# A change to a kernel

A Trainium2 kernel in raw Bass. Each change is traced through the code before it is run; then its result is given, and at the end why.

## The inputs

The reference program's inputs, by name, type and shape:

~~~text
L0_attn_x: float32 [32, 256, 128]
L0_attn_Wq: float32 [128, 128]
L0_attn_bq: float32 [128]
L0_attn_Wk: float32 [128, 128]
L0_attn_bk: float32 [128]
L0_attn_Wv: float32 [128, 128]
L0_attn_bv: float32 [128]
L0_attn_Wo: float32 [128, 128]
L0_attn_bo: float32 [128]
L0_attn_g: float32 [16]
L0_attn_Wg1: float32 [64, 128]
L0_attn_bg1: float32 [64]
L0_attn_Wg2: float32 [16, 64]
L0_attn_bg2: float32 [16]
L0_ffn_gate_w: float32 [128, 4]
L0_ffn_gate_b: float32 [4]
L0_ffn_dp_w1: float32 [128, 64]
L0_ffn_dp_b1: float32 [64]
L0_ffn_dp_w2: float32 [64, 1]
L0_ffn_dp_b2: float32 [1]
L0_ffn_ew1: float32 [4, 128, 256]
L0_ffn_eb1: float32 [4, 256]
L0_ffn_ew2: float32 [4, 256, 128]
L0_ffn_eb2: float32 [4, 128]
L0_c: float32 [32, 128]
L0_wmod: float32 [128, 768]
L1_attn_Wq: float32 [128, 128]
L1_attn_Wkv: float32 [128, 256]
L1_attn_Wo: float32 [128, 128]
L1_ffn_Wg: float32 [128, 8]
L1_ffn_bg: float32 [8]
L1_ffn_W1: float32 [8, 128, 512]
L1_ffn_b1: float32 [8, 512]
L1_ffn_W2: float32 [8, 512, 128]
L1_ffn_b2: float32 [8, 128]
L1_c: float32 [32, 128]
L1_wmod: float32 [128, 768]
~~~

## The kernel

This version passes the check below. Parts that the changes do not touch are left out, as marked.

~~~python
from contextlib import ExitStack
import concourse.bass as bass
from concourse import mybir
F32 = mybir.dt.float32
F16 = mybir.dt.float16
BF16 = mybir.dt.bfloat16
I32 = mybir.dt.int32
ALU = mybir.AluOpType
ACT = mybir.ActivationFunctionType
AX = mybir.AxisListType
B, T, D = 32, 256, 128
P = 128
TT = T // P
NT = B * TT
H, DH = 16, 8
HG = 4
NJ = H // HG
HID = 64
# ... lines 19 to 24 left out
SCALE = DH ** -0.5
# ... lines 26 to 28 left out
WSCALE = 16.0
CH = 8
BLK = 512
ROWS_E = B * T
NBLK = 2 * B * T // BLK + E1 - 1
RW = D + 4
# ... lines 35 to 39 left out
SA, CA, GA, SB, CB, GB = range(6)
NX = [HID, E0 + HID, 0, E1]
def program(nc, a, out):
    ctx = ExitStack()
    with ctx:
        def sb(name, shape, dt=F32):
            return ctx.enter_context(nc.sbuf_tensor(name, shape, dt))
# ... lines 47 to 50 left out
        x_sb = sb("x_sb", [P, NT, D])
        hTr = sb("hT", [P, NT * RW])
        hT = hTr[:, 0:NT * P]
# ... lines 54 to 56 left out
        modT = [sb(f"modT{l}", [P, 6, B]) for l in range(2)]
        wqkv = [sb(f"wqkv{l}", [P, 3 * D]) for l in range(2)]
        wo = [sb(f"wo{l}", [P, D]) for l in range(2)]
        bqkv = sb("bqkv", [P, 3 * D])
# ... lines 61 to 67 stand in the diff
        bg2 = sb("bg2", [B, H])
        gst = sb("gst", [B, H])
        shared = sb("shared", [P, 2 * E1 * F1 * P])
        w16 = [sb("w16_0", [P, 2 * E0 * F0 * P])[:].bitcast(F16).rearrange("p (w r n) -> p w r n", w=2, r=2),
               shared[:].bitcast(F16).rearrange("p (w r n) -> p w r n", w=2, r=2)]
# ... lines 73 to 75 left out
        blank = shared[:, 2 * NJ * T:2 * NJ * T + 4 * RW].rearrange("p (n c) -> p n c", c=RW)
        comb3 = [sb("comb3_0", [P, NT, 3, E0], BF16)]
        b2r = sb("b2r", [2, E1 * D], F16)
# ... lines 79 to 84 left out
        offi = sb("offi", [P, 4], I32)
        bidx = sb("bidx", [P, NBLK], I32)
        bidf = sb("bidf", [P, NBLK])
        slot = sb("slot", [P, NT, 2], I32)
        cpair = sb("cpair", [P, QN, 2])
        seen = sb("seen", [P, E1])
# ... lines 91 to 104 left out
        offg = sb("offg", [P, NBLK, 4])
        gain = sb("gain", [P, 4, 4])
        zdp = sb("zdp", [P, NT, 1])
        gsum = sb("gsum", [HID, B])
        gateG = sb("gateG", [P, B, NJ])
        ident = sb("ident", [P, P])
        ident16 = sb("ident16", [P, P], F16)
        identb = sb("identb", [P, P], BF16)
        ones = sb("ones", [P, 1])
        spare = sb("spare", [P, CH])
        maskQ = sb("maskQ", [P, P], BF16)
        cT = [sb(f"cT{l}", [P, B]) for l in range(2)]
        ce = [sb(f"ce{l}", [P, B]) for l in range(2)]
        pt = sb("pt", [P, 4, 2, 512])
        free = pt[:].rearrange("p a b c -> p (a b c)")
        wmod = [free[:, l * 6 * D:(l + 1) * 6 * D] for l in range(2)]
        graw, gsign, gmag = [free[0:B, 12 * D + n * 4 * D:12 * D + (n + 1) * 4 * D].rearrange(
            "p (n d) -> p n d", n=4) for n in range(3)]
        gl = sb("gl", [B, H])
        gs = sb("gs", [B, H])
        stats = sb("stats", [P, NT, 6])
        mean = sb("mean", [P, NT])
        rstd = sb("rstd", [P, NT])
        away = sb("away", [P, NT])
        dev = sb("dev", [P, NT])
# ... lines 130 to 135 stand in the diff
        rt1 = rt[:].rearrange("p n e -> p (n e)")[:, 0:QN * E1].rearrange("p (n e) -> p n e", e=E1)
        rank1 = rank[:].rearrange("p n e -> p (n e)")[:, 0:QN * E1].rearrange("p (n e) -> p n e", e=E1)
        rm = sb("rm", [P, NT, 1])
        kt = sb("kt", [P, NT, 1])
# ... lines 140 to 146 left out
        ksT = sb("ksT", [P, 2, NJ, T], F16)
        vs = sb("vs", [P, 2, TT, H, 32])
        oT = sb("oT", [P, NJ, T])
# ... lines 150 to 181 left out
        SP = [pb("SP0", [P, 2, 512]), pb("SP1", [P, 2, 512])]
        OP = pb("OP", [P, 2, 512])
        M = pb("M", [P, 2, 512])
        bank = [SP[0][:, 0, :], SP[0][:, 1, :], SP[1][:, 0, :], SP[1][:, 1, :],
# ... lines 186 to 193 left out
        w_in, c_in, mod_in = sem("w_in"), sem("c_in"), sem("mod_in")
# ... lines 195 to 198 left out
        silu_e, silu_r = sem("silu_e"), sem("silu_r")
        mod_mm, mod_cp, g_mm, g_fin = sem("mod_mm"), sem("mod_cp"), sem("g_mm"), sem("g_fin")
# ... lines 201 to 207 stand in the diff
                                "stat3 z3 z3T h3 lo3 lg xin back row")]
        exp_s = [sems("exp", 0, "cT cE hid relu lo row rowE y term acc turn done")]
        rt_s = sems("route", 0, "sel pos posE m2 ex slot count counts table blank blanked rows0 rows1")
        blk_s = sems("blk", 0, "xT xE hid relu lo y yE in0 in1 in2 in3 out0 out1 out2 out3 yin0 yin1 yin2 yin3 sum comb done")
# ... lines 212 to 216 left out
        LOADS = [(wqkv[0], "wqkv0"), (wqkv[1], "wqkv1"), (wo[0], "wo0"), (wo[1], "wo1"),
# ... lines 218 to 223 left out
        COLS = [E0 * F0 * P, E1 * F1 * P]
        CHUNKS = 4
        CHOSEN = [b1_ + 5 for _, b1_ in PARTS_B]
        def part_of(n):
            q = [b0 <= n < b1_ for b0, b1_ in PARTS_B].index(True)
            return q, n - PARTS_B[q][0]
        def sent_rows(q):
            return 16 * 2 * TT * sum(b1_ - b0 for b0, b1_ in PARTS_B[q % 2:q + 1:2])
        def z3_at(n):
# ... lines 233 to 238 stand in the diff
                return shared[:, at:at + COLS[0] // 2]
            return free[:, (c % 2) * COLS[l] // 2:(c % 2 + 1) * COLS[l] // 2]
        def weight_part(l, c, part):
            return w16[l][:, c // 2, part, (c % 2) * COLS[l] // 2:(c % 2 + 1) * COLS[l] // 2]
        @block.sync
        def _(sp):
            def weights(l):
                s = norm_s[1]
                for c in range(CHUNKS):
                    if l and c >= 2:
                        sp.wait_ge(s["wlo"], CHUNKS * l + c - 1)
# ... lines 250 to 256 left out
            for i in range(8):
                sp.dma_start(x_sb[:, i * 8:i * 8 + 8, :], xd[:, i * 8:i * 8 + 8, :]).then_inc(x_in[i], 16)
            weights(0)
            sp.wait_ge(g_fin, 1)
            for n in range(4):
                sp.dma_start(g_dram[n], graw[:, n, :]).then_inc(row_out, 16)
# ... lines 263 to 267 left out
            sp.wait_ge(gl_fin, 1)
            sp.dma_start(gate_dram.rearrange("g b j -> b g j"), gs[:].rearrange("b (g j) -> b g j", g=HG)).then_inc(gate_out, 16)
# ... lines 270 to 295 left out
            def turn(b):
                sp.wait_ge(s["lo"], b + 1)
                if b >= 3:
                    sp.wait_ge(s["score"], CH * (b - 2))
                for w, dst in enumerate((qs3, ks3)):
                    for t in range(TT):
                        sp.dma_start(dst[b % 3][:, :, t * P:(t + 1) * P],
                                     st2[b % 2][:, w, t * H:(t + 1) * H].rearrange("p h f d -> p (h f d)"),
                                     transpose=True).then_inc(s[f"turned{b % 3}"], 16)
# ... lines 305 to 325 left out
            sp.wait_ge(rt_s["table"], 1)
            for k in range(2):
                sp.wait_ge(rt_s[f"rows{k}"], 16 * 2 * TT * sum(b1_ - b0_ for b0_, b1_ in PARTS_B[k::2]))
            k = blk_s
            for g in range(NBLK):
# ... lines 331 to 333 left out
                sp.dma_start(xg[:, g % 4].rearrange("p n c -> p (n c)"),
                             h_dram[bass.ds(row, BLK), :].rearrange("(p g) c -> p (g c)", g=4)).then_inc(k[f"in{g % 4}"], 16)
            for g in range(4):
                sp.wait_ge(k[f"out{g}"], 16 * 4 * len(range(g, NBLK, 4)))
            yd = y_dram[0:DUMP, :].rearrange("(v p n) d -> p v n d", v=2, p=P)
            od = out.rearrange("b (t p) d -> p (b t) d", p=P)
            sp.wait_ge(k["y"], NBLK)
            for c in range(NT // 4):
# ... lines 342 to 345 left out
                if c >= 3:
                    sp.wait_ge(k["done"], c - 2)
                    sp.dma_start(od[:, 4 * (c - 3):4 * (c - 2), :], x_sb[:, 4 * (c - 3):4 * (c - 2), :]).then_inc(y_out, 16)
            for c in range(NT // 4 - 3, NT // 4):
                sp.wait_ge(k["done"], c + 1)
                sp.dma_start(od[:, 4 * c:4 * c + 4, :], x_sb[:, 4 * c:4 * c + 4, :]).then_inc(y_out, 16)
            sp.wait_ge(y_out, 16 * NT // 4)
            phase(sp, 5)
        @block.gpsimd
        def _(pool):
            one_s = ones[:, 0:1].to_broadcast([P, T])
            def weight_low(l):
                s = norm_s[1]
                for c in range(CHUNKS):
                    pool.wait_ge(s["whi"], c + 1)
                    pool.tensor_tensor(weight_part(l, c, 1), stage(l, c), weight_part(l, c, 0),
                                       ALU.subtract).then_inc(s["wlo"], 1)
            pool.memset(ident[:], 0.0)
            pool.memset(maskQ[:], 0.0)
            pool.memset(ones[:], 1.0)
            pool.drain()
            pool.affine_select(out=ident[:], in_=ident[:], compare_op=ALU.not_equal, fill=1.0,
                               base=0, pattern=[[-1, P]], channel_multiplier=1)
            pool.affine_select(out=maskQ[:], in_=maskQ[:], compare_op=ALU.is_ge, fill=NEG,
# ... lines 370 to 381 left out
            pool.iota(toki[:], pattern=[[1, NT]], base=0, channel_multiplier=NT)
            pool.iota(offi[:], pattern=[[1, 4]], base=0, channel_multiplier=4)
            pool.iota(bidx[:], pattern=[[1, NBLK]], base=0, channel_multiplier=0)
            pool.drain()
            pool.affine_select(out=tri[:], in_=tri[:], compare_op=ALU.is_ge, fill=0.0,
                               base=-1, pattern=[[1, P]], channel_multiplier=-1)
            pool.drain().then_inc(rt_s["blank"], 1)
            weight_low(0)
            for v in vsd:
                pool.memset(v, 0.0)
            pool.drain()
            for v in vsd:
                pool.memset(v[:, :, :, DH:DH + 1], 1.0)
            def send(q, n):
                r, (b0, b1_) = rt_s, PARTS_B[q]
# ... lines 397 to 405 left out
            def causal():
# ... lines 407 to 417 left out
                def low(b):
                    pool.wait_ge(s["hi"], b + 1)
                    heads = qkv[:, 0:2].rearrange("p w t (h d) -> p w (t h) d", d=DH)
                    pool.tensor_tensor(st2[b % 2][:, 0, :, 1, :], heads[:, 0], st2[b % 2][:, 0, :, 0, :], ALU.subtract)
                    pool.tensor_tensor(st2[b % 2][:, 1, :, 2, :], heads[:, 1], st2[b % 2][:, 1, :, 0, :],
                                       ALU.subtract).then_inc(s["lo"], 1)
                def place_v(b):
                    if b >= 3:
                        pool.wait_ge(s["pv"], CH * (b - 2))
                    pool.tensor_tensor(vs3[b % 3][:, :, :, 0:DH].rearrange("p t h d -> p (t h) d"),
                                       qkv[:, 2].rearrange("p t (h d) -> p (t h) d", d=DH),
                                       one_s[:, 0:T].rearrange("p (n d) -> p n d", d=DH), ALU.mult).then_inc(s["vs"], 1)
# ... lines 430 to 456 left out
            def spread_y():
                k = blk_s
                for g in range(NBLK):
                    pool.wait_ge(k["yE"], g + 1)
                    for r in range(4):
                        pool.indirect_dma_start(
                            out=y_dram, out_offset=bass.IndirectOffsetOnAxis(ap=dest[:, g % 4, r:r + 1], axis=0),
                            in_=ys[:, g % 4, r, :], in_offset=None).then_inc(k[f"out{g % 4}"], 16)
# ... lines 465 to 479 stand in the diff
                    pool.drain()
                    for k in range(3):
# ... lines 482 to 491 left out
                def lengths(b):
                    pool.wait_ge(s["guess"], b + 1)
                    newton(rn[:, b % 2], n2[:, b % 2], nt[:]).then_inc(s["rn"], 1)
                def place_v(b):
# ... lines 496 to 498 left out
                    pool.tensor_tensor(vsd[b % 3][:, :, :, 0:DH].rearrange("p t h d -> p (t h) d"),
                                       qkvd[b % 2][:, 2].rearrange("p t (h d) -> p (t h) d", d=DH),
                                       one_s[:, 0:T].rearrange("p (n d) -> p n d", d=DH), ALU.mult).then_inc(s["vs"], 1)
                def deviation(c):
                    at = slice(2 * TT * c, 2 * TT * c + 2 * TT)
# ... lines 504 to 506 left out
                    pool.tensor_tensor(away[:, at], mean[:, at], rstd[:, at], ALU.mult).then_inc(s["stat"], 1)
                def low(n):
                    pool.wait_ge(s["h"], n + 1)
                    pool.tensor_tensor(h16[:, 1, n], hcur[:, n % 2, :], h16[:, 0, n], ALU.subtract).then_inc(s["low"], 1)
# ... lines 511 to 514 left out
                for b in range(B):
# ... lines 516 to 518 left out
                        place_v(b + 2)
                    if b >= 4:
                        low(b - 4)
                    if b + 3 < B:
                        lengths(b + 3)
                low(B - 4)
                deviation(B // 2 - 1)
                for n in range(B - 3, B):
                    low(n)
            def experts(l, E):
                s = exp_s[l]
                def one(g, par):
                    for e in range(1, E):
                        pool.wait_ge(s["term"], E * g + e + 1)
                        pool.tensor_tensor(acc[:, par, :], acc[:, par, :], term[:, e % 2, :],
                                           ALU.add).then_inc(s["acc"], 1)
                        if e + 1 < E:
# ... lines 536 to 542 stand in the diff
            experts(0, E0)
            phase(pool, 3)
# ... lines 545 to 549 left out
        def _(act):
            act.wait_ge(c_in, 16 * len(CONDS))
            for l in range(2):
                act.activation(ce[l][:], cT[l][:], ACT.Exp, scale=-1.0).then_inc(silu_e, 1)
            for dst, name in LOADS:
                act.dma_start(dst[:] if name != "b2r_1" else dst, a[name]).then_inc(w_in, 16)
            act.wait_ge(w_in, 16 * len(LOADS))
            def weight_high(l, c):
                s = norm_s[1]
                act.wait_ge(s[f"wload{c % 2}"], 32 + (16 * (c // 2 + 1) if l else 0))
# ... lines 560 to 597 stand in the diff
                    act.wait_ge(s["qkv"], b + 1)
                    if b:
                        act.wait_ge(s["guess"], b)
                    act.activation(sq[:], qkvd[b % 2][:, 0:2], ACT.Square).then_inc(s["sq"], 1)
                def high(b):
                    act.wait_ge(s["scaled"], b + 1)
                    if b >= 2:
                        act.wait_ge(s[f"turned{(b - 2) % 3}"], 64 * ((b - 2) // 3 + 1))
                    heads = qkvd[b % 2][:, 0:2].rearrange("p w t (h d) -> p w (t h) d", d=DH)
                    wide = [P, TT * H, 2, DH]
                    act.activation(std[b % 2][:, 0, :, 0:3:2, :], heads[:, 0].unsqueeze(2).to_broadcast(wide), ACT.Copy)
                    act.activation(std[b % 2][:, 1, :, 0:2, :], heads[:, 1].unsqueeze(2).to_broadcast(wide),
                                   ACT.Copy).then_inc(s["hi"], 1)
                def exp(b, u):
# ... lines 612 to 615 left out
                    act.activation(pt[:, u % 4], SP[u % 2][:], ACT.Exp, scale=SCALE).then_inc(s["exp"], 1)
                def normal(n):
                    act.wait_ge(s["stat"], n // 2 + 1)
                    if n:
                        act.wait_ge(s["zT"], n)
                    for t in range(TT):
                        k = TT * n + t
                        last = act.activation(z[:, 0, t, :], x_sb[:, k, :], ACT.Identity, bias=away[:, k:k + 1],
                                              scale=rstd[:, k:k + 1])
                    last.then_inc(s["z"], 1)
                def enter(n):
                    act.wait_ge(s["zT"], n + 1)
                    if n >= 2:
                        act.wait_ge(s["lg"], n - 1)
                        act.wait_ge(s["low"], n - 1)
                    for dst in (h16[:, 0, n], hcur[:, n % 2, :]):
# ... lines 632 to 642 stand in the diff
                    exp(b, 2)
                    if b + 2 < B:
                        high(b + 2)
# ... lines 646 to 659 left out
            def router():
                s = norm_s[1]
                act.wait_ge(s["rexp"], 1)
                act.activation(rt[:], rt[:], ACT.Exp).then_inc(s["gelu"], 1)
            def causal():
                s, r = att_s[1], rt_s
                def scaled(dst, tile):
                    return act.activation(dst, x_sb[:, tile, :], ACT.Identity, bias=away[:, tile:tile + 1],
                                          scale=rstd[:, tile:tile + 1])
# ... lines 669 to 674 left out
                def enter(b):
# ... lines 676 to 678 left out
                    act.activation(ha2[:, b % 2, :], M[:, 0, 0:T], ACT.Identity, bias=modT[1][:, SA, b:b + 1],
                                   scale=modT[1][:, CA, b:b + 1]).then_inc(s["ha"], 1)
# ... lines 681 to 778 left out
            def blocks():
                k = blk_s
                for g in range(NBLK):
                    e = act.value_load(bexpi[0:1, g:g + 1], min_val=0, max_val=E1 - 1)
                    for f in range(F1):
# ... lines 784 to 790 left out
                        act.activation(relu[:, f, :], bank[f], ACT.Relu, bias=bias,
                                       scale=1.0 / WSCALE).then_inc(k["relu"], 1)
            def experts(l, E, F):
                s = exp_s[l]
                def one(g, par, first=False):
                    for e in range(E):
                        for f in range(F):
# ... lines 798 to 803 left out
                            act.activation(hid[:, e % 2, f, 0, :], bank[k % 4], ACT.Relu,
                                           bias=b1[l][:, k:k + 1], scale=1.0 / WSCALE)
                            act.activation(relu[:, k % 4, :], bank[k % 4], ACT.Relu,
                                           bias=b1[l][:, k:k + 1], scale=1.0 / WSCALE).then_inc(s["relu"], 1)
# ... lines 808 to 810 left out
                        act.activation(crow[:, e % 2, :], bank[6], ACT.Copy).then_inc(s["rowE"], 1)
# ... lines 812 to 826 left out
        def _(dve):
            def first_stats(chunks):
                for i in chunks:
# ... lines 830 to 877 stand in the diff
                dve.drain()
                return dve.tensor_scalar(yi, yi, -1.0, float(0x5F3759DF), ALU.mult, ALU.add)
# ... lines 880 to 889 left out
            def statistics(at=slice(0, NT)):
# ... lines 891 to 897 left out
                dve.tensor_scalar(v, v, 1.0 / D, LN_EPS, ALU.mult, ALU.add)
                dve.drain()
# ... lines 900 to 953 stand in the diff
                s = att_s[0]
                def take(b):
                    if b >= 2:
                        dve.wait_ge(s["vs"], b - 1)
                    for t in range(TT):
                        dve.wait_ge(s["proj"], TT * b + t + 1)
                        last = dve.tensor_tensor(qkvd[b % 2][:, :, t, :], M[:, t, 0:3 * D].rearrange("p (w d) -> p w d", w=3),
                                                 bqkv[:].rearrange("p (w d) -> p w d", w=3), ALU.add)
                    last.then_inc(s["qkv"], 1)
                def lengths(b):
                    x, y = n2[:, b % 2], rn[:, b % 2]
                    dve.wait_ge(s["sq"], b + 1)
                    dve.tensor_reduce(x.unsqueeze(2), sq[:].rearrange("p w t (h d) -> p (w t h) d", d=DH), AX.X, ALU.add)
                    dve.drain()
                    dve.tensor_scalar(x, x, NORM_EPS ** 2, None, ALU.max)
                    dve.drain()
                    guess(y, x).then_inc(s["guess"], 1)
                def unit(b):
                    heads = qkvd[b % 2][:, 0:2].rearrange("p w t (h d) -> p (w t h) d", d=DH)
                    dve.wait_ge(s["rn"], b + 1)
                    dve.tensor_tensor(heads, heads, rn[:, b % 2].unsqueeze(2).to_broadcast([P, 2 * TT * H, DH]),
                                      ALU.mult).then_inc(s["scaled"], 1)
                def low(b):
                    dve.wait_ge(s["hi"], b + 1)
                    heads = qkvd[b % 2][:, 0:2].rearrange("p w t (h d) -> p w (t h) d", d=DH)
                    wide = [P, TT * H, 2, DH]
                    for w, dst in enumerate((std[b % 2][:, 0, :, 1:4:2, :], std[b % 2][:, 1, :, 2:4, :])):
                        last = dve.tensor_tensor(dst, heads[:, w].unsqueeze(2).to_broadcast(wide),
                                                 std[b % 2][:, w, :, 0:1, :].to_broadcast(wide), ALU.subtract)
                    last.then_inc(s["lo"], 1)
                def tail_t(b, i):
                    dve.wait_ge(s["pv"], CH * b + 4 * i + 4)
                    dve.transpose(oT[:, 2 * i:2 * i + 2, :].rearrange("p j t -> p (j t)"), OP[:, i, :]).then_inc(s["o"], 1)
# ... lines 987 to 996 left out
                def tail_w(b):
                    dve.wait_ge(s["wo"], b + 1)
                    w = OP[:, 1, T:T + TT * D].rearrange("p (t d) -> p t d", t=TT)
                    dve.tensor_tensor(ao[:], w, bo[:].unsqueeze(1).to_broadcast([P, TT, D]), ALU.add).then_inc(s["wr"], 1)
# ... lines 1001 to 1007 left out
                def variance(c):
                    at = slice(2 * TT * c, 2 * TT * c + 2 * TT)
# ... lines 1010 to 1017 left out
                    guess(rstd[:, at], v).then_inc(s["var"], 1)
                def extra(n):
                    nx, par = NX[1], n % 2
                    dve.wait_ge(s["lg"], n + 1)
                    dve.tensor_tensor(xt[:, par], M[:, 1, 0:TT * nx].rearrange("p (t x) -> p t x", t=TT),
                                      bx[1][:].unsqueeze(1).to_broadcast([P, TT, nx]), ALU.add).then_inc(s["xin"], 1)
                def depth(n):
                    nx, par = NX[1], n % 2
                    dve.drain()
                    dve.tensor_copy(logit[0][:, TT * n:TT * n + TT, :], xt[:, par, :, 0:E0])
# ... lines 1028 to 1044 stand in the diff
                for b in range(B):
                    if b >= 4:
                        extra(b - 4)
# ... lines 1048 to 1207 left out
            def weight_low(c):
                s = norm_s[1]
                dve.wait_ge(s["whi"], CHUNKS + c + 1)
                dve.tensor_tensor(weight_part(1, c, 1), stage(1, c), weight_part(1, c, 0), ALU.subtract).then_inc(s["wlo"], 1)
            def choose(q):
                r, (b0, b1_) = rt_s, PARTS_B[q]
                n = TT * (b1_ - b0)
                L = logit[1][:, TT * b0:TT * b1_, :]
# ... lines 1216 to 1318 left out
                def take(g):
                    dve.wait_ge(k["xT"], g + 1)
                    if g >= 2:
                        dve.wait_ge(k["hid"], F1 * (g - 1))
                    dve.tensor_copy(hg[:, g % 2].rearrange("p v n -> p (v n)"), bank[6 + g % 2].bitcast(F16)).then_inc(k["xE"], 1)
# ... lines 1324 to 1337 left out
                def low(g, f):
                    dve.wait_ge(k["relu"], F1 * g + f + 1)
                    dve.tensor_tensor(hid1[:, g % 2, f, 1, :], relu[:, f, :], hid1[:, g % 2, f, 0, :],
                                      ALU.subtract).then_inc(k["lo"], 1)
# ... lines 1342 to 1367 left out
            def route(n, l, E):
# ... lines 1369 to 1379 left out
                L = logit[l]
# ... lines 1381 to 1433 left out
                def low(g, e):
                    for f in range(F):
                        k = e * F + f
                        dve.wait_ge(s["relu"], E * F * g + k + 1)
                        dve.tensor_tensor(hid[:, e % 2, f, 1, :], relu[:, k % 4, :], hid[:, e % 2, f, 0, :],
                                          ALU.subtract).then_inc(s["lo"], 1)
# ... lines 1440 to 1501 left out
        def _(pe):
            pe.wait_ge(idents, 1)
            pe.wait_ge(mod_in, 16 * len(MODS))
# ... lines 1505 to 1569 stand in the diff
                        pe.wait_ge(s["xin" if t else "h"], b - 6)
                    pe.matmul(M[:, t, 0:3 * D], hT[:, b * T + t * P:b * T + (t + 1) * P], wqkv[0][:],
                              start=True, stop=True).then_inc(s["proj"], 1)
# ... lines 1573 to 1612 left out
                def turn(n):
                    pe.wait_ge(s["z"], n + 1)
                    pe.wait_ge(s["qkv"], min(n + 7, B))
                    if n:
                        pe.wait_ge(s["h"], n)
                    for t in range(TT):
                        last = pe.transpose(M[:, 0, t * P:(t + 1) * P], z[:, 0, t, :], ident[:])
                    last.then_inc(s["zT"], 1)
                def router(n):
                    nx = NX[1]
                    pe.wait_ge(s["h"], n + 1)
                    if n:
                        pe.wait_ge(s["xin"], n)
                    for t in range(TT):
# ... lines 1627 to 1635 stand in the diff
                        if CH * b + u >= 2:
                            values((CH * b + u - 2) // CH, (u - 2) % CH)
# ... lines 1638 to 1652 left out
            def experts(l, E, F):
                s = exp_s[l]
                PARTS = [(0, 0), (0, 1), (1, 0)]
                def weights(g, par, first=False):
# ... lines 1657 to 1661 left out
                    last.then_inc(s["cT"], 1)
# ... lines 1663 to 1689 left out
                def turn(g, par):
                    pe.wait_ge(s["acc"], (E - 1) * (g + 1))
                    pe.wait_ge(s["cE"], min(g + 3, NG))
                    for t in range(GT):
                        last = pe.transpose(bank[7][:, t * P:(t + 1) * P], acc[:, par, t * P:(t + 1) * P], ident[:])
                    last.then_inc(s["turn"], 1)
# ... lines 1696 to 1991 left out
def layout(i):
    import numpy as np
    def c(v):
        return np.ascontiguousarray(v)
    def rep(v, n=P):
        return c(np.broadcast_to(np.asarray(v).reshape(1, -1), (n, np.asarray(v).size)))
# ... lines 1998 to 2003 left out
    for l in range(2):
        a[f"cT{l}"] = c(i[f"L{l}_c"].T)
        a[f"wmod{l}"] = c(i[f"L{l}_wmod"])
    a["wqkv0"] = c(np.concatenate([i["L0_attn_Wq"].T, i["L0_attn_Wk"].T, i["L0_attn_Wv"].T], axis=1))
    a["wqkv1"] = c(np.concatenate([i["L1_attn_Wq"], i["L1_attn_Wkv"]], axis=1))
    by_group = np.arange(D).reshape(NJ, HG, DH).transpose(1, 0, 2).reshape(-1)
# ... lines 2010 to 2016 stand in the diff
    a["dpw2"], a["dpb2"] = rep(i["L0_ffn_dp_w2"]), rep(i["L0_ffn_dp_b2"])
    heads = np.arange(H).reshape(NJ, HG).T.reshape(-1)
    a["wg2"], a["bg2"], a["g"] = c(i["L0_attn_Wg2"].T[:, heads]), rep(i["L0_attn_bg2"][heads], B), rep(i["L0_attn_g"][heads], B)
# ... lines 2020 to 2035 left out
~~~

## The check

Each version is built for the chip and then run in the instruction-level simulator with its race detector on. The run must end, and the outputs must be finite and agree with the reference within bounds. A version can fail by a data race, a semaphore race, a deadlock, NaN or inf, wrong values, a read of memory that it has not written, or a refusal by the build. The simulator fills memory that was never written with NaN and refuses most reads of bytes that still belong to an earlier tile.

## Change 1, to the kernel above

~~~diff
--- before.py
+++ after.py
@@ -61,7 +61,7 @@
         bo = sb("bo", [P, D])
         mv = sb("mv", [P, 2 * TT, 2])
         wx = [sb("wx0", [P, NX[0]]), sb("wx1", [P, NX[1]]), None, sb("wx3", [P, NX[3]])]
-        bx = [sb("bx0", [P, NX[0]]), sb("bx1", [P, NX[1]]), None, sb("bx3", [P, NX[3]])]
+        bx = [sb("bx0", [HID, 1]), sb("bx1", [P, NX[1]]), None, sb("bx3", [P, NX[3]])]
         dpw2 = sb("dpw2", [P, HID])
         dpb2 = sb("dpb2", [P, 1])
         wg2 = sb("wg2", [HID, H])
@@ -130,6 +130,7 @@
         var = sb("var", [P, NT])
         z = sb("z", [P, 2, TT, D])
         hcur = sb("hcur", [P, 2, T])
+        gact = sb("gact", [HID, 2, T])
         xt = sb("xt", [P, 2, TT, HID + E0])
         rt = sb("rt", [P, NT, E0])
         rank = sb("rank", [P, NT, E0])
@@ -201,7 +202,7 @@
         gl_mm, gl_in, gl_exp, gl_fin = sem("gl_mm"), sem("gl_in"), sem("gl_exp"), sem("gl_fin")
         def sems(kind, n, names):
             return {k: sem(f"{kind}{n}_{k}") for k in names.split()}
-        norm_s = [sems("norm", 0, "z zT h hT x xin gelu gmm gsum"),
+        norm_s = [sems("norm", 0, "stat z zT h x gelu"),
                   sems("norm", 1, "gelu rexp wload0 wload1 whi wlo")]
         att_s = [sems("att", 0, "proj qkv sq guess rn scaled hi lo turned0 turned1 turned2 vs score exp pv o aT wo wr x var stat z zT h low lg xin"),
                  sems("att", 1, "init stat z2 z2T ha proj raw hi lo vs turned0 turned1 turned2 again0 again1 again2 mfill mred mrow score exp sel pv o aT wo wr x "
@@ -233,6 +234,7 @@
             return z[:, n % 2 if n >= B - 4 else 1]
         def z3_bank(n):
             return bank[n % 2] if n >= B - 5 else M[:, 1]
+        HEAD = 8
         def stage(l, c):
             if l == 0:
                 at = (0, 512, 1024, 4096)[c]
@@ -465,15 +467,6 @@
                 for c in range(NT // 4):
                     pool.wait_ge(k[f"yin{c % 4}"], 32 * (c // 4 + 1))
                     pool.tensor_tensor(yb[:, c % 4, 0], yb[:, c % 4, 0], yb[:, c % 4, 1], ALU.add).then_inc(k["sum"], 1)
-            def keep():
-                s = norm_s[0]
-                def one(b, par):
-                    pool.wait_ge(s["h"], b + 1)
-                    pool.tensor_tensor(hT[:, bass.ts(b, T)], hcur[:, par, :], one_s[:, 0:T],
-                                       ALU.mult).then_inc(s["hT"], 1)
-                with pool.Fori(0, B // 4) as i:
-                    for k in range(4):
-                        one(4 * i + k, k % 2)
             def dense():
                 s = att_s[0]
                 def newton(y, x, t):
@@ -536,7 +529,6 @@
                             pool.drain()
                 for g in range(NG):
                     one(g, g % 2)
-            keep()
             dense()
             phase(pool, 1)
             phase(pool, 2)
@@ -560,38 +552,30 @@
                 act.activation(weight_part(l, c, 0), stage(l, c), ACT.Copy, scale=WSCALE)
                 act.drain()
                 act.activation(stage(l, c), stage(l, c), ACT.Copy, scale=WSCALE).then_inc(s["whi"], 1)
-            def norm():
+            def norm(b):
                 s = norm_s[0]
-                def mod(b, par, first=False):
-                    act.wait_ge(s["zT"], b + 1)
-                    if not first:
-                        act.wait_ge(s["hT"], b - 1)
-                        act.wait_ge(s["x"], b - 1)
-                    act.activation(hcur[:, par, :], bank[par][:, 0:T], ACT.Identity,
-                                   bias=modT[0][:, SA, bass.ds(b, 1)],
-                                   scale=modT[0][:, CA, bass.ds(b, 1)]).then_inc(s["h"], 1)
-                def gelu(b, par):
-                    act.wait_ge(s["xin"], b + 1)
-                    act.activation(xt[:, par, :, 0:HID], xt[:, par, :, 0:HID], ACT.Gelu).then_inc(s["gelu"], 1)
-                def one(b, par, first=False):
-                    mod(b, par, first)
-                    if not first:
-                        gelu(b - 2, par)
-                for b in range(4):
-                    one(b, b % 2, b < 2)
-                with act.Fori(1, B // 4) as i:
-                    for k in range(4):
-                        one(4 * i + k, k % 2)
-                gelu(B - 2, 0)
-                gelu(B - 1, 1)
-            for c in range(CHUNKS):
-                weight_high(0, c)
+                act.wait_ge(s["zT"], b + 1)
+                act.activation(hT[:, b * T:(b + 1) * T], bank[b % 2][:, 0:T], ACT.Identity,
+                               bias=modT[0][:, SA, b:b + 1], scale=modT[0][:, CA, b:b + 1]).then_inc(s["h"], 1)
+            def gate(b):
+                s = norm_s[0]
+                act.wait_ge(s["x"], b + 1)
+                act.drain()
+                act.activation(gact[:, b % 2], bank[2 + b % 2][0:HID, 0:T], ACT.Gelu, bias=bx[0][:, 0:1],
+                               accum_out=gsum[:, b:b + 1]).then_inc(s["gelu"], 1)
+            def gates(n):
+                if n:
+                    gate(n - 1)
+                if n < B:
+                    norm(n)
+            def sigmoid():
+                act.wait_ge(gl_in, 1)
+                act.activation(gl[:], gl[:], ACT.Exp, scale=-1.0)
+                act.activation(gs[:], gst[:], ACT.Exp, scale=-1.0)
+                act.drain().then_inc(gl_exp, 1)
             act.wait_ge(mod_cp, 2)
-            norm()
-            act.wait_ge(gl_in, 1)
-            act.activation(gl[:], gl[:], ACT.Exp, scale=-1.0)
-            act.activation(gs[:], gst[:], ACT.Exp, scale=-1.0)
-            act.drain().then_inc(gl_exp, 1)
+            for n in range(HEAD):
+                gates(n)
             def dense():
                 s = att_s[0]
                 def square(b):
@@ -632,11 +616,16 @@
                         last = act.activation(dst, M[:, 0, 0:T], ACT.Identity, bias=modT[0][:, SB, n:n + 1],
                                               scale=modT[0][:, CB, n:n + 1])
                     last.then_inc(s["h"], 1)
-                square(0)
-                square(1)
-                high(0)
-                square(2)
-                high(1)
+                steps = [(square, 0), (square, 1), (high, 0), (square, 2), (high, 1)]
+                for n in range(HEAD, B + 1):
+                    gates(n)
+                    k = n - HEAD
+                    if k % 4 == 1 and k // 4 < 5:
+                        step, b = steps[k // 4]
+                        step(b)
+                for c in range(CHUNKS):
+                    weight_high(0, c)
+                sigmoid()
                 for b in range(B):
                     exp(b, 0)
                     exp(b, 1)
@@ -830,48 +819,6 @@
                     dve.wait_ge(x_in[i], 16)
                     for k in range(8):
                         dve.bn_stats(stats[:, 8 * i + k, :], x_sb[:, 8 * i + k, :])
-            dve.wait_ge(rt_s["blank"], 1)
-            dve.tensor_copy(bidf[:], bidx[:])
-            dve.memset(blank[:, :, D:D + 1], float(B * T))
-            dve.memset(blank[:, :, D + 3:D + 4], -1.0)
-            for g in range(NBLK):
-                dve.tensor_scalar(offg[:, g, :], offi[:], float(g * BLK), None, ALU.add)
-            dve.memset(seen[:], 0.0)
-            dve.drain().then_inc(rt_s["blank"], 1)
-            dve.wait_ge(w_in, 16 * len(LOADS))
-            b2w = oT[0:2].rearrange("p j t -> p (j t)")
-            dve.tensor_scalar(b2w, b2w, WSCALE, None, ALU.mult)
-            dve.drain()
-            dve.tensor_copy(b2r[:], b2w)
-            dve.drain()
-            dve.scalar_tensor_tensor(b2r[:], b2r[:], ident[0:2, 1:2], b2w, ALU.mult, ALU.subtract)
-            dve.wait_ge(silu_e, 2)
-            for l in range(2):
-                dve.tensor_scalar(ce[l][:], ce[l][:], 1.0, None, ALU.add)
-            dve.drain()
-            for l in range(2):
-                dve.reciprocal(ce[l][:], ce[l][:])
-            dve.drain()
-            for l in range(2):
-                dve.tensor_tensor(ce[l][:], ce[l][:], cT[l][:], ALU.mult).then_inc(silu_r, 1)
-            first_stats(range(3))
-            for l in range(2):
-                dve.wait_ge(mod_mm, l + 1)
-                dve.tensor_copy(modT[l][:].rearrange("p m b -> p (m b)"), bank[l][:, 0:6 * B])
-            dve.drain()
-            for l in range(2):
-                dve.tensor_scalar(modT[l][:, CA, :], modT[l][:, CA, :], 1.0, None, ALU.add)
-                dve.tensor_scalar(modT[l][:, CB, :], modT[l][:, CB, :], 1.0, None, ALU.add).then_inc(mod_cp, 1)
-            dve.wait_ge(g_mm, 1)
-            dve.tensor_copy(graw.rearrange("p n d -> p (n d)"), bank[2][0:B, :])
-            dve.drain()
-            flat = [v.rearrange("p n d -> p (n d)") for v in (graw, gsign, gmag)]
-            dve.tensor_scalar(flat[1], flat[0], 0.0, 2.0, ALU.is_ge, ALU.mult)
-            dve.scalar_tensor_tensor(flat[2], flat[0], -1.0, flat[0], ALU.mult, ALU.max)
-            dve.drain()
-            dve.tensor_scalar(flat[2], flat[2], 0.25, None, ALU.max)
-            dve.drain()
-            dve.scalar_tensor_tensor(flat[0], flat[1], -1.0, flat[2], ALU.add, ALU.mult).then_inc(g_fin, 1)
             def guess(y, x):
                 yi = y.bitcast(I32)
                 dve.tensor_scalar(yi, x.bitcast(I32), 1, None, ALU.logical_shift_right)
@@ -900,54 +847,83 @@
                 dve.scalar_tensor_tensor(v, d, 0.25, v, ALU.mult, ALU.add)
                 dve.drain()
                 rsqrt(rstd[:, at], v, d)
-            def norm():
-                s = norm_s[0]
-                first_stats(range(3, 8))
-                dve.drain()
-                statistics()
-                def ln(b, par, first=False):
-                    if not first:
-                        dve.wait_ge(s["zT"], b - 1)
-                    for t in range(TT):
-                        k = bass.ds(2 * b + t, 1)
-                        dve.tensor_scalar(z[:, par, t, :], x_sb[:, 2 * b + t, :], mean[:, k],
-                                          rstd[:, k], ALU.subtract, ALU.mult).then_inc(s["z"], 1)
-                def extra(b, par):
-                    dve.wait_ge(s["x"], b + 1)
-                    src = bank[2 + par][:, 0:TT * HID].rearrange("p (t x) -> p t x", t=TT)
-                    dve.tensor_tensor(xt[:, par, :, 0:HID], src, bx[0][:].unsqueeze(1).to_broadcast([P, TT, HID]),
-                                      ALU.add).then_inc(s["xin"], 1)
-                def sums(b, par):
-                    dve.wait_ge(s["gmm"], b + 1)
-                    dve.tensor_copy(gsum[:, bass.ds(b, 1)], bank[4 + par][0:HID, 0:1]).then_inc(s["gsum"], 1)
-                def one(b, par, lag=4):
-                    ln(b, par, lag < 2)
-                    if lag == 4:
-                        sums(b - 4, par)
-                    if lag >= 2:
-                        extra(b - 2, par)
-                for b in range(4):
-                    one(b, b % 2, b // 2 * 2)
-                with dve.Fori(1, B // 4) as i:
-                    for k in range(4):
-                        one(4 * i + k, k % 2)
-                for par in range(2):
-                    sums(B - 4 + par, par)
-                    extra(B - 2 + par, par)
-                for par in range(2):
-                    sums(B - 2 + par, par)
             def tile_stats(k, tiles):
                 for t in range(tiles):
                     dve.bn_stats(stats[:, k + t, :], x_sb[:, k + t, :])
-            norm()
-            dve.wait_ge(gl_mm, 1)
-            dve.scalar_tensor_tensor(gl[:], bank[6][0:B, 0:H], 1.0 / T, bg2[:], ALU.mult, ALU.add).then_inc(gl_in, 1)
-            dve.wait_ge(gl_exp, 1)
-            dve.tensor_scalar(gl[:], gl[:], 1.0, None, ALU.add)
+            def conditions():
+                dve.wait_ge(silu_e, 2)
+                for l in range(2):
+                    dve.tensor_scalar(ce[l][:], ce[l][:], 1.0, None, ALU.add)
+                dve.drain()
+                for l in range(2):
+                    dve.reciprocal(ce[l][:], ce[l][:])
+                dve.drain()
+                for l in range(2):
+                    dve.tensor_tensor(ce[l][:], ce[l][:], cT[l][:], ALU.mult).then_inc(silu_r, 1)
+            def modulations():
+                for l in range(2):
+                    dve.wait_ge(mod_mm, l + 1)
+                    dve.tensor_copy(modT[l][:].rearrange("p m b -> p (m b)"), bank[4 + l][:, 0:6 * B])
+                dve.drain()
+                for l in range(2):
+                    dve.tensor_scalar(modT[l][:, CA, :], modT[l][:, CA, :], 1.0, None, ALU.add)
+                    dve.tensor_scalar(modT[l][:, CB, :], modT[l][:, CB, :], 1.0, None, ALU.add).then_inc(mod_cp, 1)
+            def gains():
+                dve.wait_ge(g_mm, 1)
+                dve.tensor_copy(graw.rearrange("p n d -> p (n d)"), bank[6][0:B, :])
+                dve.drain()
+                flat = [v.rearrange("p n d -> p (n d)") for v in (graw, gsign, gmag)]
+                dve.tensor_scalar(flat[1], flat[0], 0.0, 2.0, ALU.is_ge, ALU.mult)
+                dve.scalar_tensor_tensor(flat[2], flat[0], -1.0, flat[0], ALU.mult, ALU.max)
+                dve.drain()
+                dve.tensor_scalar(flat[2], flat[2], 0.25, None, ALU.max)
+                dve.drain()
+                dve.scalar_tensor_tensor(flat[0], flat[1], -1.0, flat[2], ALU.add, ALU.mult).then_inc(g_fin, 1)
+            def blanks():
+                dve.wait_ge(rt_s["blank"], 1)
+                dve.tensor_copy(bidf[:], bidx[:])
+                dve.memset(blank[:, :, D:D + 1], float(B * T))
+                dve.memset(blank[:, :, D + 3:D + 4], -1.0)
+                for g in range(NBLK):
+                    dve.tensor_scalar(offg[:, g, :], offi[:], float(g * BLK), None, ALU.add)
+                dve.memset(seen[:], 0.0)
+                dve.drain().then_inc(rt_s["blank"], 1)
+            def bias_rows():
+                dve.wait_ge(w_in, 16 * len(LOADS))
+                b2w = oT[0:2].rearrange("p j t -> p (j t)")
+                dve.tensor_scalar(b2w, b2w, WSCALE, None, ALU.mult)
+                dve.drain()
+                dve.tensor_copy(b2r[:], b2w)
+                dve.drain()
+                dve.scalar_tensor_tensor(b2r[:], b2r[:], ident[0:2, 1:2], b2w, ALU.mult, ALU.subtract)
+            def ln(b):
+                s = norm_s[0]
+                if b >= 2:
+                    dve.wait_ge(s["zT"], b - 1)
+                for t in range(TT):
+                    k = slice(TT * b + t, TT * b + t + 1)
+                    last = dve.tensor_scalar(z[:, b % 2, t, :], x_sb[:, TT * b + t, :], mean[:, k], rstd[:, k],
+                                             ALU.subtract, ALU.mult)
+                last.then_inc(s["z"], 1)
+            def static_gate():
+                dve.wait_ge(gl_mm, 1)
+                dve.scalar_tensor_tensor(gl[:], bank[4][0:B, 0:H], 1.0 / T, bg2[:], ALU.mult, ALU.add).then_inc(gl_in, 1)
+                dve.wait_ge(gl_exp, 1)
+                dve.tensor_scalar(gl[:], gl[:], 1.0, None, ALU.add)
+                dve.drain()
+                dve.scalar_tensor_tensor(gs[:], gs[:], 1.0, gl[:], ALU.add, ALU.mult)
+                dve.drain()
+                dve.reciprocal(gs[:], gs[:]).then_inc(gl_fin, 1)
+            conditions()
+            first_stats(range(2))
             dve.drain()
-            dve.scalar_tensor_tensor(gs[:], gs[:], 1.0, gl[:], ALU.add, ALU.mult)
+            statistics(slice(0, 16))
+            modulations()
+            for b in range(HEAD):
+                ln(b)
+            first_stats(range(2, 8))
             dve.drain()
-            dve.reciprocal(gs[:], gs[:]).then_inc(gl_fin, 1)
+            statistics(slice(16, NT))
             o4 = oT[:].rearrange("p j (s c) -> p j s c", c=32)
             r4 = rs[:].rearrange("p (j s) o -> p j s o", j=NJ)
             def dense():
@@ -1028,17 +1004,20 @@
                     for t in range(TT):
                         dve.scalar_tensor_tensor(xt[:, par, t, E0:nx], xt[:, par, t, E0:nx], 0.0, dpw2[:],
                                                  ALU.max, ALU.mult, accum_out=zdp[:, TT * n + t, :])
-                take(0)
-                lengths(0)
-                take(1)
-                lengths(1)
-                unit(0)
-                low(0)
-                dve.drain()
-                take(2)
-                lengths(2)
-                unit(1)
-                low(1)
+                steps = {1: [(take, 0)], 3: [(lengths, 0)], 5: [(take, 1)], 7: [(lengths, 1)], 8: [(unit, 0)], 10: [(low, 0)],
+                         12: [(take, 2)], 14: [(lengths, 2)], 16: [(unit, 1)], 18: [(low, 1)]}
+                for n in range(HEAD, B):
+                    ln(n)
+                    for step, b in steps.get(n - HEAD, []):
+                        if step is take:
+                            dve.drain()
+                        step(b)
+                    if n - HEAD == 6:
+                        gains()
+                dve.drain()
+                bias_rows()
+                blanks()
+                static_gate()
                 dve.drain()
                 dve.wait_ge(gate_in, 16 * HG)
                 dve.wait_ge(row_in, 16)
@@ -1505,65 +1484,42 @@
             for l in range(2):
                 pe.wait_ge(silu_r, l + 1)
                 for m in range(6):
-                    last = pe.matmul(bank[l][:, m * B:(m + 1) * B], wmod[l][:, m * D:(m + 1) * D], ce[l][:],
+                    last = pe.matmul(bank[4 + l][:, m * B:(m + 1) * B], wmod[l][:, m * D:(m + 1) * D], ce[l][:],
                                      start=True, stop=True)
                 last.then_inc(mod_mm, 1)
             for n in range(4):
                 l, m = n // 2, (GA, GB)[n % 2]
-                last = pe.matmul(bank[2][0:B, n * D:(n + 1) * D], ce[l][:], wmod[l][:, m * D:(m + 1) * D],
+                last = pe.matmul(bank[6][0:B, n * D:(n + 1) * D], ce[l][:], wmod[l][:, m * D:(m + 1) * D],
                                  start=True, stop=True)
             last.then_inc(g_mm, 1)
-            pe.wait_ge(mod_cp, 2)
-            pe.wait_ge(g_fin, 1)
             pe.wait_ge(w_in, 16 * len(LOADS))
-            def norm():
+            def norm(b):
                 s = norm_s[0]
-                def turn(b, par, first=False):
-                    if not first:
-                        pe.wait_ge(s["h"], b - 1)
-                    for t in range(TT):
-                        pe.wait_ge(s["z"], TT * b + t + 1)
-                        last = pe.transpose(bank[par][:, t * P:(t + 1) * P], z[:, par, t, :], ident[:])
-                    last.then_inc(s["zT"], 1)
-                def project(b, par, first=False):
-                    pe.wait_ge(s["h"], b + 1)
-                    if not first:
-                        pe.wait_ge(s["xin"], b - 1)
-                    for t in range(TT):
-                        last = pe.matmul(bank[2 + par][:, t * HID:(t + 1) * HID],
-                                         hcur[:, par, t * P:(t + 1) * P], wx[0][:], start=True, stop=True)
-                    last.then_inc(s["x"], 1)
-                def gate_sum(b, par, first=False):
-                    pe.wait_ge(s["gelu"], b + 1)
-                    if not first:
-                        pe.wait_ge(s["gsum"], b - 1)
-                    for t in range(TT):
-                        last = pe.matmul(bank[4 + par][0:HID, 0:1], xt[:, par, t, 0:HID], ones[:],
-                                         start=(t == 0), stop=(t == TT - 1))
-                    last.then_inc(s["gmm"], 1)
-                def one(b, par, lag=5):
-                    turn(b, par, lag < 2)
-                    if lag >= 1:
-                        project(b - 1, 1 - par, lag < 3)
-                    if lag >= 3:
-                        gate_sum(b - 3, 1 - par, lag < 5)
-                for b in range(8):
-                    one(b, b % 2, min(b, 5))
-                with pe.Fori(2, B // 4) as i:
-                    for k in range(4):
-                        one(4 * i + k, k % 2)
-                project(B - 1, 1)
-                for b in range(B - 3, B):
-                    gate_sum(b, b % 2)
-            norm()
-            pe.wait_ge(norm_s[0]["gsum"], B)
-            pe.matmul(bank[6][0:B, 0:H], gsum[:], wg2[:], start=True, stop=True).then_inc(gl_mm, 1)
+                pe.wait_ge(s["z"], b + 1)
+                if b >= 2:
+                    pe.wait_ge(s["h"], b - 1)
+                for t in range(TT):
+                    last = pe.transpose(bank[b % 2][:, t * P:(t + 1) * P], z[:, b % 2, t, :], ident[:])
+                last.then_inc(s["zT"], 1)
+            def gate(b):
+                s = norm_s[0]
+                pe.wait_ge(s["h"], b + 1)
+                if b >= 2:
+                    pe.wait_ge(s["gelu"], b - 1)
+                pe.matmul(bank[2 + b % 2][0:HID, 0:T], wx[0][:], hT[:, b * T:(b + 1) * T],
+                          start=True, stop=True).then_inc(s["x"], 1)
+            def gates(n):
+                if n < B:
+                    norm(n)
+                if n:
+                    gate(n - 1)
+            for n in range(HEAD):
+                gates(n)
             def dense():
                 s = att_s[0]
                 def project(b, t):
                     if b == 0:
-                        pe.wait_ge(norm_s[0]["hT"], B)
-                        pe.wait_ge(gl_in, 1)
+                        pe.wait_ge(g_fin, 1)
                     else:
                         pe.wait_ge(s["qkv"], b)
                     if b >= 7:
@@ -1627,9 +1583,15 @@
                         last = pe.matmul(M[:, 1, t * nx:(t + 1) * nx], hcur[:, n % 2, t * P:(t + 1) * P], wx[1][:],
                                          start=True, stop=True)
                     last.then_inc(s["lg"], 1)
-                for b in range(3):
-                    for t in range(TT):
-                        project(b, t)
+                for n in range(HEAD, B + 1):
+                    gates(n)
+                    k = n - HEAD
+                    if k in (0, 4, 11):
+                        for t in range(TT):
+                            project((0, 4, 11).index(k), t)
+                pe.wait_ge(norm_s[0]["gelu"], B)
+                pe.matmul(bank[4][0:B, 0:H], gsum[:], wg2[:], start=True, stop=True).then_inc(gl_mm, 1)
+                pe.wait_ge(gl_in, 1)
                 for b in range(B):
                     for u in range(CH):
                         score(b, u)
@@ -2010,7 +1972,7 @@
     a["wo0"], a["wo1"] = c(i["L0_attn_Wo"].T[by_group]), c(i["L1_attn_Wo"][by_group])
     a["bqkv0"] = rep(np.concatenate([i["L0_attn_bq"], i["L0_attn_bk"], i["L0_attn_bv"]]))
     a["bo0"] = rep(i["L0_attn_bo"])
-    a["wx0"], a["bx0"] = c(i["L0_attn_Wg1"].T), rep(i["L0_attn_bg1"])
+    a["wx0"], a["bx0"] = c(i["L0_attn_Wg1"].T), c(i["L0_attn_bg1"].reshape(HID, 1))
     a["wx1"] = c(np.concatenate([i["L0_ffn_gate_w"], i["L0_ffn_dp_w1"]], axis=1))
     a["bx1"] = rep(np.concatenate([i["L0_ffn_gate_b"], i["L0_ffn_dp_b1"]]))
     a["wx3"], a["bx3"] = c(i["L1_ffn_Wg"]), rep(i["L1_ffn_bg"])
~~~

### Trace

1. The hunks in order.
- `bx0` shrinks to [HID,1].
- `gact` [HID,2,T] is added.
- `norm_s[0]` keeps stat, z, zT, h, x and gelu; hT, xin, gmm and gsum go.
- `HEAD = 8` is new.
- Pool loses `keep()` (hcur to hT).
- ACT: `norm(b)` writes hT directly, and `gate(b)` does Gelu from bank 2/3 with `accum_out` into gsum. The four `weight_high(0, c)` calls and the sigmoid move into `dense()`, after the steps square/high.
- DVE: the prologue is split into functions. `gains()` runs at `n - HEAD == 6`; `bias_rows`, `blanks` and `static_gate` run after the loop.
- PE: modulation goes to banks 4/5, gains to bank 6. The early wait on g_fin moves into `project`. Projections 0, 1, 2 run at k = 0, 4, 11.
- Layout: bx0 becomes a column.

2. `bx0`, wx0 and gact operands. `pe.matmul(bank[2 + b % 2][0:HID, 0:T], wx[0][:], hT[...])` has stationary [128,64] and moving [128,256], so the output is [64,256] fp32, 1 KiB, inside one bank. The bias `bx[0][:, 0:1]` is [64,1], matching 64 output partitions, and layout gives `reshape(HID, 1)`. gsum [HID,B] takes a [64,1] column. Shapes close. gact costs 2 KiB per partition while bx0 gives back about a quarter KiB; the total cannot be formed from the printed lines.

3. Does every gate read a written hT? PE `gate(b)` waits `s["h"], b + 1`, and ACT's `norm(b)` increments h after writing that slice. b=0: h≥1. b=31: h≥32. Closed by that wait.

4. The two-bank ring for z and zT. PE `norm(b)` waits z≥b+1 and, from b=2, h≥b-1, so ACT has read bank b%2 for b-2. DVE `ln(b)` waits zT≥b-1 before rewriting z[b%2]. For b=2: zT≥1, transpose 0 done. For b=31: zT≥30, transpose 29 done. The gate ring: PE waits gelu≥b-1 before reusing bank 2+b%2, which frees b-2. Both rings are covered.

5. Can the gate chain stall by itself? PE order is norm(0); norm(1), gate(0); norm(2), gate(1). ACT order is norm(0); gate(0), norm(1); gate(1), norm(2). PE norm(1) needs only z≥2. PE gate(0) needs h≥1 and feeds ACT gate(0), then ACT norm(1) gives h=2 for PE gate(1). PE norm(2) needs h≥1. The first eight trips progress. `first_stats(range(2))` covers tiles 0 to 15 and `statistics(slice(0, 16))` the same, which is exactly ln(0) to ln(7).

6. Startup: DVE `conditions()` waits silu_e≥2, from ACT's two Exp calls, and increments silu_r twice. PE waits silu_r and raises mod_mm. DVE `modulations()` reads banks 4 and 5, then increments mod_cp twice. ACT waits mod_cp≥2 before `gates(0)`. PE then writes gains to bank[6], raises g_mm and goes into `gates`. No wait there depends on g_fin. This part flows.

7. Now the moved g_fin wait. PE enters `dense()` with n=8: `gates(8)` does norm(8) and gate(7), then k=0 is in `(0, 4, 11)`, so it calls `project(0, 0)`. With b==0 this executes `pe.wait_ge(g_fin, 1)`. Who raises g_fin? The last line of DVE `gains()`, `.then_inc(g_fin, 1)`. Its only printed call is `if n - HEAD == 6: gains()`, n=14.

8. What does DVE do before n=14? n=8: `ln(8)` waits zT≥7, met; `steps.get(0, [])` is empty. n=9: `ln(9)` waits zT≥8, met by PE norm(7). Then steps[1] is `(take, 0)`: a drain, then `take(0)`. b is 0, so the vs wait is skipped, and t=0 executes `dve.wait_ge(s["proj"], 1)`. proj is raised only by the matmul inside `project`, after the g_fin wait.

9. So PE at k=0 holds for g_fin, which DVE raises at n=14, while DVE at n=9 holds for proj≥1, which only that held PE stream can raise. Is there an earlier call to `gains()`? The prologue call list is conditions, first_stats, statistics, modulations, ln, first_stats, statistics; it has none, and the dense loop is printed whole. Each engine's stream runs its waits in program order, so no schedule steps past either one. This is a cycle on every run.

10. A second look at moved blocks: ACT's `weight_high(0, c)`. Pool still executes `weight_low(0)` before its vsd memsets and before `dense()`, and its first act is `pool.wait_ge(s["whi"], c + 1)`. whi now rises only after ACT's loop to n=B. In that loop ACT at k=9 runs `high(0)`, waiting scaled≥1. scaled comes from DVE `unit(0)`, which waits rn≥1, and rn comes from Pool's `lengths` inside its `dense()`. Pool stands behind whi. That closes ACT → DVE → Pool → ACT, an independent second cycle even if the first were absent.

11. Would a race appear before the stall? gains output sits in bank[6]. The full bank list is partly left out, but bank 6 being part of M would explain why `project` waits g_fin. PE's project cannot write it before DVE's read, since that very wait holds it. Banks 4/5 are read by `modulations()` after mod_mm, and bank[4] is rewritten only after the loop. Nothing unordered is met there.

12. ACT `gate(b)` writes gact[b%2] over its own gate(b-2) output, with `act.drain()` between; nothing else printed reads gact. gsum columns are distinct and PE waits gelu≥B before reading them. No race there.

13. Late DVE blocks: `blanks()` and `bias_rows()` now follow the loop. They write shared, offg, b2r and oT-derived values, but execution stops before reaching them, so they cannot be met first.

14. Weighing: the g_fin/proj cycle is certain and is reached at n=9 on DVE and k=0 on PE. The whi/scaled/rn cycle is equally fixed but lies later. Space and hidden lines leave a small remainder. The forecast is that the run stops with PE waiting on g_fin and DVE on proj.

Verdict before the run: it deadlocks (chance of passing: 2 in 100).

### Result

The version deadlocked.

~~~text
DeadlockException: Deadlock detected!
simulate(): machine quiescent with 27 timeline(s) still parked — deadlock:
  core 0 I-10838: parked on SemWait { wait: SyncWait { sync_type: semaphore, id: 140, ant_name: Some("att0_proj"), wait_mode: sem_ge_imm, wait_value: Some(1), wait_reg: None }, receive_overhead_ns: 7 }
  core 0 I-1393: parked on SemWait { wait: SyncWait { sync_type: semaphore, id: 138, ant_name: Some("norm1_whi"), wait_mode: sem_ge_imm, wait_value: Some(1), wait_reg: None }, receive_overhead_ns: 35 }
[cut]
~~~

## Trying a fix

Step 9 found the wait on `att0_proj` for 1: DVE's `take(0)`, before `gains()`. Step 10 found Pool's on `norm1_whi` for 1. The rest is cut. `gains()` and `weight_high` must precede the steps; `wlo` restores ordering that `keep()` gave.

~~~diff
--- before.py
+++ after.py
@@ -617,4 +617,6 @@
                                               scale=modT[0][:, CB, n:n + 1])
                     last.then_inc(s["h"], 1)
+                for c in range(CHUNKS):
+                    weight_high(0, c)
                 steps = [(square, 0), (square, 1), (high, 0), (square, 2), (high, 1)]
                 for n in range(HEAD, B + 1):
@@ -624,6 +626,4 @@
                         step, b = steps[k // 4]
                         step(b)
-                for c in range(CHUNKS):
-                    weight_high(0, c)
                 sigmoid()
                 for b in range(B):
@@ -1013,5 +1013,5 @@
                             dve.drain()
                         step(b)
-                    if n - HEAD == 6:
+                    if n - HEAD == 0:
                         gains()
                 dve.drain()
@@ -1521,4 +1521,5 @@
                     if b == 0:
                         pe.wait_ge(g_fin, 1)
+                        pe.wait_ge(norm_s[1]["wlo"], CHUNKS)
                     else:
                         pe.wait_ge(s["qkv"], b)
~~~

DVE raises `g_fin` at n=8, before `take(0)`. ACT gives four `whi` counts before its first `square`, so Pool reaches four `wlo` and enters `dense()`. No wait on those paths needs `proj`, and the later steps keep their old order. The risk lies in left-out aliases of `shared` and `pt`, and in the late `blanks()`. Space is unchanged. These leave a real chance of a second fault. Chance of passing: 66 in 100.

The patched version passed the check.

The run confirms that both cycles are gone, in the simulator only, not on a chip. Moving `gains()` and `weight_high` cures them; they keep their place in `dense()` but lose their later slots. The `wlo` wait adds order that neither cycle needed, on a guess at left-out aliases, and no run tested it alone. "`weight_high` must precede the steps" is too strong for the cycle alone: preceding ACT's `gates(17)` is enough. Preceding only `high(0)`, which comes after `gates(17)` in the same trip, is not: `gate(16)` there waits for PE's `gate(16)`, PE's `norm(17)` before it waits for DVE's `ln(17)`, and DVE stands in `unit(0)` at n=16. With the added `wlo` wait, which holds PE at n=8, `weight_high` must precede ACT's `gates(9)`.

## Why change 1 failed

The rule follows from the in-order streams: a wait must not precede, in program order, what its producer needs. Before the change, DVE raised g_fin in its prologue, before any `take`, and ACT ran `weight_high(0, c)` before `norm()`, so Pool was free to reach `dense()`. A chip would hang too: the Trainium skill's page on debugging hangs lists unsatisfiable semaphore waits as a usual cause.

The trace in hindsight. Steps 7 to 9 decided the first cycle, and step 10 the second, which is real in the code. The parked whi wait fits the second but follows from the first as well, since PE's stop holds ACT, so the message does not prove it separately. Step 1 is false in "`norm_s[0]` keeps stat": stat is new in that list, which held z, zT, h, hT, x, xin, gelu, gmm and gsum. Step 11 guessed from the left-out bank list that bank 6 belongs to M. Step 10 rested partly on Pool's early `lengths`, whose calls are left out. It is false that ACT gets as far as `high(0)` in the second cycle: even without the first, ACT would stop earlier in that trip, in `gate(16)` on x≥17, because DVE's `unit(0)` at n=16 stands before `ln(17)`, which PE's `norm(17)` needs. The cycle then also runs through PE. Step 2 left the space total open; the build evidently gave a program, and the patched version, which adds no buffer, passed.

To carry over. When prologue work is folded into interleaved engine loops, write each moved wait beside the trip at which its increment now runs, and check that the producer's earlier trips need nothing that the waiting engine gives only after that wait, directly or through a third engine. Follow also each engine that still does the old prologue work first, as Pool's `weight_low(0)` did here.
